# A change to a kernel

A Trainium2 kernel in raw Bass. Each change is traced through the code before it is run; then its result is given, and at the end why.

## The inputs

The reference program's inputs, by name, type and shape:

~~~text
L0_attn_x: float32 [2, 1024, 128]
L0_attn_W_q: float32 [128, 128]
L0_attn_W_k: float32 [128, 128]
L0_attn_W_v: float32 [128, 128]
L0_attn_W_o: float32 [128, 128]
L0_ffn_ln_gamma: float32 [128]
L0_ffn_ln_beta: float32 [128]
L0_ffn_fc1_q: int32 [128, 512]
L0_ffn_fc1_scales: float32 [1, 512]
L0_ffn_fc1_bias: float32 [512]
L0_ffn_fc2_q: int32 [512, 128]
L0_ffn_fc2_scales: float32 [4, 128]
L0_ffn_fc2_bias: float32 [128]
L1_attn_ln_gamma: float32 [128]
L1_attn_ln_beta: float32 [128]
L1_attn_Wq: float32 [128, 128]
L1_attn_bq: float32 [128]
L1_attn_Wk: float32 [128, 128]
L1_attn_bk: float32 [128]
L1_attn_Wv: float32 [128, 128]
L1_attn_bv: float32 [128]
L1_attn_Wo: float32 [128, 128]
L1_attn_bo: float32 [128]
L1_attn_mu: float32 [1, 1, 1, 1]
L1_ffn_w_gate: int32 [384, 128]
L1_ffn_w_up: int32 [384, 128]
L1_ffn_w_down: int32 [128, 384]
L2_attn_norm1_g: float32 [128]
L2_attn_norm1_b: float32 [128]
L2_attn_qkv_w: float32 [384, 128]
L2_attn_proj_w: float32 [128, 128]
L2_attn_proj_b: float32 [128]
L2_attn_norm2_g: float32 [128]
L2_attn_norm2_b: float32 [128]
L2_attn_fc1_w: float32 [512, 128]
L2_attn_fc1_b: float32 [512]
L2_attn_fc2_w: float32 [128, 512]
L2_attn_fc2_b: float32 [128]
L2_ffn_gate_w: float32 [16, 128]
L2_ffn_gate_bias: float32 [16]
L2_ffn_gate_proj: float32 [16, 176, 128]
L2_ffn_up_proj: float32 [16, 176, 128]
L2_ffn_down_proj: float32 [16, 128, 176]
L2_ffn_shared_gate_w: float32 [352, 128]
L2_ffn_shared_up_w: float32 [352, 128]
L2_ffn_shared_down_w: float32 [128, 352]
L3_attn_Wq: float32 [128, 128]
L3_attn_bq: float32 [128]
L3_attn_Wk: float32 [128, 128]
L3_attn_bk: float32 [128]
L3_attn_Wv: float32 [128, 128]
L3_attn_bv: float32 [128]
L3_attn_Wo: float32 [128, 128]
L3_attn_bo: float32 [128]
L3_ffn_Wr: float32 [128, 8]
L3_ffn_br: float32 [8]
L3_ffn_W1: float32 [8, 128, 512]
L3_ffn_b1: float32 [8, 512]
L3_ffn_W2: float32 [8, 512, 128]
L3_ffn_b2: float32 [8, 128]
~~~

## The kernel

This version passes the check below. Parts that the changes do not touch are left out, as marked.

~~~python
import concourse.bass as bass
from concourse import mybir
from contextlib import ExitStack
F32 = mybir.dt.float32
BF16 = mybir.dt.bfloat16
F32R = mybir.dt.float32r
I32 = mybir.dt.int32
ALU = mybir.AluOpType
ACT = mybir.ActivationFunctionType
AX = mybir.AxisListType
P = 128
D = 128
B = 2
S = 1024
TOK = B * S
NT = TOK // P
CH = 512
NC = TOK // CH
# ... lines 19 to 23 left out
KT = S // P
# ... lines 25 to 38 left out
R2 = 25
HID2 = E2 * I2
NARENA = 32768
PIECES = (0, 3584, 14784, 23552, NARENA, NARENA + TOK)
E3, F3 = 8, 512
# ... lines 44 to 51 left out
def sandwich(nc, x, w, cols, rows, rope, fc1q, fc2q, s2row, l1int, l2fc, r2w, r2b, moe2,
             r3b, moe3a, moe3b, consts, out):
    ctx = ExitStack()
    with ctx:
# ... lines 56 to 92 left out
        NMX, NBX = sb("NMX", [P, NT]), sb("NBX", [P, NT])
# ... lines 94 to 96 left out
        PS = ctx.enter_context(nc.psum_tensor("PS", [P, 8 * CH], F32))
        def bank(i, a=0, b=CH):
            return PS[:, i * CH + a:i * CH + b]
# ... lines 100 to 106 left out
        def chunk(buf, c):
            if isinstance(c, int):
                return buf[:, c * CH:(c + 1) * CH]
            return buf[:, bass.ds(c * CH, CH)]
        def col(name, n=0):
            return C[:, COLS[name] + n:COLS[name] + n + 1]
# ... lines 113 to 118 left out
        hR = rounded(NARENA, TOK)
# ... lines 120 to 145 left out
        v_own = sem("v_own")
# ... lines 147 to 149 left out
        x_var, x_scale, x_sum = sem("x_var"), sem("x_scale"), sem("x_sum")
# ... lines 151 to 157 left out
        class Own:
# ... lines 159 to 163 left out
            def wait(self):
                self.eng.wait_ge(self.s, self.n)
            def link(self, ins):
                self.mark(ins)
                self.wait()
        class Edge:
# ... lines 170 to 180 left out
            def n_y(self, c):
                return self.count(c, lambda e: e.norm_y)
# ... lines 183 to 193 left out
            def wait_y(self, eng, c):
                eng.wait_ge(self.y, c + 1 if self.inner else self.n_y(c))
# ... lines 196 to 208 left out
        def dve_y(dve, own, e, c):
            e.wait_y(dve, c)
            if e.add is not None:
                own.wait()
                own.link(dve.scalar_tensor_tensor(out=chunk(XH, c), in0=bank(e.y_at[c]), scalar=e.add,
                                                  in1=chunk(XH, c), op0=ALU.mult, op1=ALU.add))
            dve_stats(dve, own, STY, MVY[:, e.slot], e.y_tile, c).then_inc(y_var, 1)
        def dve_x(dve, own, e, c):
            if e.norm_y:
                dve.wait_ge(y_root, e.n_y(c))
                for t in tiles(c):
                    ins = dve.scalar_tensor_tensor(out=tile(X, t), in0=e.y_tile(t), scalar=RSY[:, e.slot, t:t + 1],
                                                   in1=tile(X, t), op0=ALU.mult, op1=ALU.add)
                ins.then_inc(x_sum, 1)
                dve.wait_ge(x_sum, e.n_y(c))
            elif e.inner:
                e.wait_y(dve, c)
                own.wait()
                own.link(dve.tensor_tensor(chunk(XH, c), chunk(XH, c), bank(e.y_at[c]), ALU.add))
            else:
                dve.wait_ge(x_in[c], 16)
            if e.turn:
                dve_stats(dve, own, STX, MVX, lambda t: tile(e.stream(), t), c).then_inc(x_var, 1)
# ... lines 232 to 244 left out
        def dve_edge(dve, own, e, before=lambda c: None):
# ... lines 246 to 254 left out
        def pool_y(own, e, c):
            pool, k = own.eng, four(c)
            pool.wait_ge(y_var, e.n_y(c))
            own.link(pool.tensor_scalar(VEY[:, k], MVY[:, e.slot, k, 1], 1.0, EPS, ALU.mult, ALU.add))
            pool.tensor_tensor(RSY[:, e.slot, k], VEY[:, k], ROOT[:, k], ALU.pow).then_inc(y_root, 1)
        def pool_x(own, e, c):
            pool, k = own.eng, four(c)
            a, b = (1.0, EPS) if e.eps2 is None else (1.0 + EPS2[e.eps2], EPS * EPS2[e.eps2])
            pool.wait_ge(x_var, e.n_x(c))
            own.mark(pool.tensor_scalar(NMX[:, k], MVX[:, k, 0], -1.0, None, ALU.mult))
            own.link(pool.tensor_scalar(VEX[:, k], MVX[:, k, 1], a, b, ALU.mult, ALU.add))
            own.link(pool.tensor_tensor(RSX[:, k], VEX[:, k], ROOT[:, k], ALU.pow))
            if c in e.pool_apply:
                for t in tiles(c):
                    ins = pool.tensor_scalar(tile(XN, t), tile(e.stream(), t), NMX[:, t:t + 1], RSX[:, t:t + 1],
                                             ALU.add, ALU.mult)
                ins.then_inc(xn_ready, 1)
            else:
                pool.tensor_tensor(NBX[:, k], NMX[:, k], RSX[:, k], ALU.mult).then_inc(x_scale, 1)
# ... lines 274 to 285 left out
        def act_apply(act, e, c):
            act.wait_ge(x_scale, e.n_scale(c))
            for t in tiles(c):
                ins = act.activation(tile(XN, t), tile(e.stream(), t), ACT.Identity, scale=RSX[:, t:t + 1],
                                     bias=NBX[:, t:t + 1])
# ... lines 291 to 326 left out
        A = {}
        def sems(L, names):
            for nm in names.split():
                A[L, nm] = sem(f"L{L}_{nm}")
# ... lines 331 to 518 left out
        def pe_y(pe, t, pairs, bias, at=4 * CH, ready=None):
# ... lines 520 to 527 left out
        def act_attention_end(act, L, at, chunks=(2, 3)):
            for c in chunks:
                act.wait_ge(A[L, "aT"], c + 1)
                act.activation(chunk(hT, c), bank(at[c - 2]), ACT.Copy).then_inc(A[L, "aTs"], 1)
# ... lines 532 to 721 left out
        def dve_beside_attend0(dve, own, g, s):
            e = edges[1]
            if g == 6 and s in (10, 11):
                c = s - 10
                dve.wait_ge(A[0, "aT"], c + 1)
                dve.tensor_copy(chunk(hT, c), bank(2 * c + 1)).then_inc(A[0, "aTs"], 1)
# ... lines 728 to 736 left out
            if g == 7 and s in (9, 10):
                c = s - 9
                dve.wait_ge(xt_ready, e.n_x(c))
                dve.tensor_scalar(chunk(hT, c), bank(e.t_at[c]), e.scale, e.bias, ALU.mult, ALU.add).then_inc(h_ready, 1)
# ... lines 741 to 837 left out
        def pe_tile(pe, n, j):
# ... lines 839 to 846 left out
            for f in range(a, b):
                kt, h = divmod(f, HG)
                r = slice(64 * (h % 2), 64 * (h % 2) + rows)
# ... lines 850 to 865 left out
        def pe_keep_clock_before(pe, count):
            pe.wait_ge(x_sum, edges[2].n_y(2))
# ... lines 868 to 930 left out
        def dve_beside_gated(dve, own, hf):
# ... lines 932 to 936 left out
            if hf == 9:
                for c in range(QH):
                    dve.wait_ge(A[1, "aT"], c + 1)
                    dve.tensor_copy(chunk(hT, c), bank(7)).then_inc(A[1, "aTs"], 1)
            if hf in (10, 11):
                dve_y(dve, own, edges[3], hf - 10)
                dve_x(dve, own, edges[3], hf - 10)
            if hf == 12:
                for c in range(QH):
                    dve.wait_ge(xt_ready, edges[3].n_x(c))
                    dve.tensor_copy(chunk(hT, c), bank(7)).then_inc(h_ready, 1)
# ... lines 948 to 998 left out
        def dve_mu_rows(dve, own):
            t, p0, r1, p1, r2 = MU1[:, 0:1], MUP[:, 0:1], MU1[:, 1:2], MUP[:, 1:2], MU1[:, 2:3]
            own.link(dve.tensor_scalar(t, col("mu"), -1.0 / SCORE_SCALE, None, ALU.mult))
# ... lines 1002 to 1017 left out
        def pool_values1(pool, own):
            for g in range(NG):
# ... lines 1020 to 1024 left out
                if g in (5, 6):
                    pool_y(own, edges[3], g - 5)
                    pool_x(own, edges[3], g - 5)
# ... lines 1028 to 1056 left out
        MG = arena(3584, R2 * P)
        MU = arena(6784, R2 * P)
        MD = arena(9984, R2 * P)
# ... lines 1060 to 1064 left out
        MGH, MUH = rounded(14784, R2 * P), rounded(14784 + R2 * P, R2 * P)
        MDH = rounded(0, R2 * P)
        MGL, MUL, MDL = [rounded(3584 + R2 * P * i, R2 * P) for i in range(3)]
        M3AH, M3BH = rounded(3584, E3 * F3), rounded(3584 + E3 * F3, E3 * F3)
        M3AL, M3BL = rounded(14784, E3 * F3), rounded(14784 + E3 * F3, E3 * F3)
        HTL = {5: rounded(14784 + 2 * R2 * P, TOK), 7: rounded(28672, TOK)}
# ... lines 1071 to 1082 left out
        def sp_late(sp):
# ... lines 1084 to 1090 left out
            last = R2 * (NC - 1)
            early = {}
            for part, e0, e1 in ((3, 0, 2), (4, 2, 4), (5, 4, E3)):
                k = slice(e0 * F3, e1 * F3)
                gm = SHARED5 - (-e1 * F3 // P)
                um = SHARED5 - (-(18880 - 17984 + e1 * F3) // P)
                early.setdefault(min(gm, R2) if part < 5 else R2, []).append(("gm", part, M3A[:, k], moe3a[:, k]))
                early.setdefault(min(um, R2), []).append(("um", part, M3B[:, k], moe3b[:, k]))
# ... lines 1099 to 1103 left out
            for c in range(NC):
                for r in range(SHARED5, R2):
                    sp_weights5(sp, c, r)
                    if (c, r) == (1, SHARED5 + 6):
                        sp_weights_out5(sp, 1)
                    if c == NC - 1 and r >= SHARED5 + 4:
                        sp_experts7(r - 4)
            for r in range(R2 - 4, R2 + 1):
                sp_experts7(r)
            sp.wait_ge(A[5, "um"], N5)
            sp_weights_out7(sp, 0)
            sp.wait_ge(A[5, "p"], N5)
# ... lines 1116 to 1122 left out
        def ffn_sems(n):
            for nm in ("f_w", "f_mm", "f_act"):
                A[n, nm] = sem(f"S{n}_{nm}")
# ... lines 1126 to 1132 left out
        def pe_ffn_unit(pe, n, w1, u):
            if u >= 2:
                pe.wait_ge(A[n, "f_act"], u - 1)
            c, m = divmod(u, 4)
            pe.matmul(bank(FB[n][u % 2]), w1[:, m * P:m * P + P], chunk(hT, c), start=True, stop=True)\
              .then_inc(A[n, "f_mm"], 1)
        def pe_ffn_down(pe, n, w2, hid, bias, c):
            pe.wait_ge(A[n, "f_act"], 4 * c + 4)
            for i in range(TPC):
                pe_y(pe, TPC * c + i, [(hid[c % 2][:, m, i * P:i * P + P], w2[:, m * D:m * D + D])
                                       for m in range(4)], bias)
        def act_ffn(act, n, c, hid, func, scale, bias):
            if c >= 2:
                act.wait_ge(y_ready, YB[n] + c - 1)
            for u in range(4 * c, 4 * c + 4):
                act_ffn_unit(act, n, u, hid, func, scale, bias)
        def act_ffn_unit(act, n, u, hid, func, scale, bias):
            c, m = divmod(u, 4)
            act.wait_ge(A[n, "f_mm"], u + 1)
            act.activation(hid[c % 2][:, m, :], bank(FB[n][m % 2]), func, bias=bias(m),
# ... lines 1153 to 1158 left out
        for nm in ("w", "gm", "mm", "sg", "mul"):
# ... lines 1160 to 1163 left out
        def pe_glu_gate(pe, n):
            c, m = divmod(n, M3)
            pe.wait_ge(h_ready, edges[3].n_x(c))
            if n:
                pe.wait_ge(A[3, "sg"], n)
            pe.matmul(bank(2), LF[:, m * P:m * P + P], chunk(hT, c), start=True, stop=True)\
              .then_inc(A[3, "gm"], 1)
        def pe_glu_up(pe, n):
            c, m = divmod(n, M3)
            if n:
                pe.wait_ge(A[3, "mul"], n)
            pe.matmul(bank(3), LF[:, 384 + m * P:384 + m * P + P], chunk(hT, c),
# ... lines 1176 to 1181 left out
        def act_glu(act, n):
# ... lines 1183 to 1185 left out
            act.activation(SG3[n % 2], bank(2), ACT.Silu).then_inc(A[3, "sg"], 1)
        def dve_glu(dve, n):
            c, m = divmod(n, M3)
            dve.wait_ge(A[3, "sg"], n + 1)
# ... lines 1190 to 1199 left out
        VF = work(6144, NT * 130).rearrange("p (t e) -> p t e", e=130)
# ... lines 1201 to 1210 left out
        def pe_feature(pe, c, i):
# ... lines 1212 to 1215 left out
            elif i == 2:
                pe.wait_ge(x_sum, edges[4].n_y(c + 1))
            elif c == QH:
                pe.wait_ge(A[4, "o"], 3 + i)
            if i == 0:
                ins = pe.matmul(job_bank(c, i), W[:, WM["q2"], :], chunk(hT, c), start=True, stop=True)
# ... lines 1222 to 1427 left out
        def dve_feature(dve, own, c, i):
            j = 3 * c + i
            src, t1, t2 = job_bank(c, i), T1[j % 2], T2[j % 2]
            dst = chunk(QFT, c)
# ... lines 1432 to 1444 left out
        def act_linear_turned(act, c):
            act.wait_ge(A[4, "aT"], c + 1)
            act.activation(chunk(hT, c), bank(c % 2), ACT.Copy).then_inc(A[4, "aTs"], 1)
        def act_first_between(act):
            e1, e2 = edges[1], edges[2]
            def silu(u):
                act_ffn_unit(act, 1, u, HID0, ACT.Silu, lambda m: col("s1", m), lambda m: col("fb1", m))
# ... lines 1452 to 1492 left out
            act.wait_ge(x_sum, e2.n_y(1))
# ... lines 1494 to 1498 left out
        def act_between(act):
            e3, e4, e4b, e5 = edges[3], edges[4], edges["4b"], edges[5]
            def gelu(u):
                act_ffn_unit(act, 4, u, HID4, ACT.Gelu, None, lambda m: col("fb2", m))
# ... lines 1503 to 1594 left out
        def pe_lin_features(pe, c, part):
            if part == 0:
# ... lines 1597 to 1599 left out
                pe.matmul(bank(6), W[:, WM["q3"], :], chunk(hT, c), start=True, stop=True).then_inc(A[6, "mm"], 1)
# ... lines 1601 to 1608 left out
        def act_lin_features(act, c, part):
            if part == 0:
# ... lines 1611 to 1614 left out
                act.activation(TA6[0], bank(6), ACT.Exp, bias=col("bq3"))
                act.activation(TA6[1], bank(6), ACT.Relu, bias=col("bq3")).then_inc(A[6, "exp"], 1)
# ... lines 1617 to 1627 left out
        def dve_lin_features(dve, c, part):
            b = c % QH
            if part == 0:
                dve.wait_ge(A[6, "exp"], 3 * c + 1)
                if c == 2:
                    dve.wait_ge(A[7, "htl"], 2)
# ... lines 1634 to 1662 left out
        def act_lin_out(act, b):
            for c in range(QH * b, QH * b + QH):
                act.wait_ge(A[6, "aT"], c + 1)
                act.activation(chunk(hT, c), bank(6 + c % QH), ACT.Copy).then_inc(A[6, "aTs"], 1)
        def dve_top_k(dve, own, vals, e, k, sel, best, tmp, nt=NT):
            a, b, c = tmp
            for t in range(nt):
                ins = dve.max(best[:, t, :], vals[:, t, :])
            own.link(ins)
            kth = best[:, :, k - 1:k].broadcast_to([P, nt, e])
# ... lines 1673 to 1688 stand in the diff
        def dve_bf16_parts(dve, own, src, dst, rest, e):
            own.link(dve.tensor_copy(dst[:, :, 0, 0:e], src))
            own.link(dve.tensor_tensor(rest, src, dst[:, :, 0, 0:e], ALU.subtract))
            own.link(dve.tensor_copy(dst[:, :, 1, 0:e], rest))
            return dve.tensor_tensor(dst[:, :, 2, 0:e], rest, dst[:, :, 1, 0:e], ALU.subtract)
        def grid(at, e):
            return work(at, NT * e).rearrange("p (t e) -> p t e", e=e)
        for n in (5, 7):
            for nm in ("lg", "sc", "sc2", "cw", "cwT", "cwTs") if n == 7 else ("lg", "sc", "cw", "cwT", "cwTs", "wx"):
                A[n, nm] = sem(f"S{n}_{nm}")
        CW5 = work(7168, NT * E2).rearrange("p (t e) -> p t e", e=E2)
# ... lines 1700 to 1727 left out
        def owners(r):
            k = ORDER5[r]
            cuts = [(e, max(k * P, e * I2), min(k * P + P, e * I2 + I2)) for e in range(E2)]
            return [(e, slice(a - k * P, z - k * P)) for e, a, z in cuts if a < z]
# ... lines 1732 to 1735 left out
        def sp_weights5(sp, c, r):
            n = weighted(R2 * c + r)
            slot = n % len(WB5)
            if n >= len(WB5):
                k, j = divmod(n - len(WB5), R2 - SHARED5)
                sp.wait_ge(A[5, "p"], R2 * k + SHARED5 + j + 1)
# ... lines 1742 to 1744 left out
        def weights_landed5(c, r):
            n = weighted(R2 * c + r)
            done = [(k, j) for k in range(NC) for j in range(SHARED5, R2)][0:n + 1]
            return n % len(WB5), 16 * sum(len(owners(j)) for m, (k, j) in enumerate(done) if m % len(WB5) == n % len(WB5))
        def dve_clear5(dve, own):
            own.mark(dve.memset(SCAN5, 1.0))
            own.wait()
# ... lines 1752 to 1758 left out
        def dve_route5_a(dve, own, b):
            top1, top2, low, best, gs, gr = G5
            pair = CMP5[0].rearrange("p t g k -> p (t g k)")
            hi, lo = [pair[:, 64 * i:64 * i + 64].rearrange("p (n j) -> p n j", j=2) for i in range(2)]
# ... lines 1763 to 1768 left out
            own.link(dve.tensor_tensor(lo, v[:, :, 0:2], v[:, :, 2:4], ALU.min))
            dve.tensor_tensor(flat[0], hi[:, :, 0], hi[:, :, 1], ALU.max)
            dve.tensor_tensor(flat[1], hi[:, :, 0], hi[:, :, 1], ALU.min)
            own.link(dve.tensor_tensor(flat[2], lo[:, :, 0], lo[:, :, 1], ALU.max))
            own.link(dve.tensor_tensor(best, top2, low, ALU.max))
            own.link(dve.tensor_tensor(gs, top1, best, ALU.add))
# ... lines 1775 to 1793 left out
        def dve_route5_c(dve, own, b):
            own.wait()
# ... lines 1796 to 1806 left out
        def dve_route5_d(dve, own, b):
            own.wait()
# ... lines 1809 to 1813 left out
        for nm in ("htl", "w", "w_own", "gm", "um", "sg", "t", "p", "hi", "h", "dm", "ot"):
# ... lines 1815 to 1821 left out
        for nm in ("htl", "w", "w_own"):
# ... lines 1823 to 1829 left out
        SHARED5 = 3
# ... lines 1831 to 1833 left out
        def weighted(i):
            c, r = divmod(i, R2)
            return (R2 - SHARED5) * c + max(0, r - SHARED5)
        def pool_split5(pool, m, k):
            raw, hi, rest = dict(g=(MG, MGH, MGL), u=(MU, MUH, MUL), d=(MD, MDH, MDL))[m]
            at = slice(k * RP * P, (k + 1) * RP * P)
# ... lines 1840 to 1844 left out
        def pool_rest_of_h(pool, n, c):
            pool.wait_ge(h_ready, edges[n].n_x(c))
            pool.tensor_tensor(chunk(HTL[n], c), chunk(XH, c), chunk(hR, c).bitcast(F32), ALU.subtract)\
                .then_inc(A[n, "htl"], 1)
        def pe_parts(pe, dst, w, x, start, stop):
            pe.matmul(dst, w[0], x[0], start=start, stop=False)
            pe.matmul(dst, w[0], x[1], start=False, stop=False)
            return pe.matmul(dst, w[1], x[0], start=False, stop=stop)
# ... lines 1853 to 1861 left out
            ins.then_inc(y_ready, 1)
        N5 = R2 * NC
# ... lines 1864 to 1870 stand in the diff
            eng.wait_ge(A[5, "sg"], i + 1)
            eng.wait_ge(w5_in[slot], landed)
            eng.tensor_tensor(WB5[slot], SG5[i % 2], WB5[slot], ALU.mult).then_inc(A[5, "t"], 1)
        def pe_moe5(pe):
            def down(i):
                c, r = divmod(i, R2)
# ... lines 1877 to 1883 left out
                k = slice(ORDER5[r] * D, ORDER5[r] * D + D)
                pe_hidden_parts(pe, bank(5), (MDH[:, k], MDL[:, k]), (HD5[i % LAG5], HL5[i % LAG5]),
                                r == 0, r == R2 - 1, A[5, "h"], i + 1).then_inc(A[5, "dm"], 1)
            def gate(i):
                c, r = divmod(i, R2)
                k = slice(ORDER5[r] * P, ORDER5[r] * P + P)
                if r == 0:
                    pe.wait_ge(A[5, "htl"], c + 1)
                pe_split5(pe, c, r, "g")
                if i >= 2:
                    pe.wait_ge(A[5, "sg"], i - 1)
                pe_parts(pe, bank(i % 2), (MGH[:, k], MGL[:, k]), (chunk(hR, c), chunk(HTL[5], c)),
                         True, True).then_inc(A[5, "gm"], 1)
            gate(0)
            for i in range(N5):
                c, r = divmod(i, R2)
                x = (chunk(hR, c), chunk(HTL[5], c))
                k = slice(ORDER5[r] * P, ORDER5[r] * P + P)
                if i + 1 < N5:
# ... lines 1903 to 1908 left out
                pe_parts(pe, up_bank5(i), (MUH[:, k], MUL[:, k]), x, True, True).then_inc(A[5, "um"], 1)
                if i >= LAG5:
# ... lines 1911 to 1916 stand in the diff
                pe_turn_weights5(pe, 0)
            if c == 0 and r == 5:
# ... lines 1919 to 1929 left out
            if c and r == (11 if c == 3 else 4):
                if c == 1:
                    pe.wait_ge(A[5, "cwTs"], 2)
                if c == 3:
                    pe.wait_ge(A[7, "lgs"], 2)
# ... lines 1935 to 1941 stand in the diff
            if c in (1, 2) and r == 17:
                pe_lin_features(pe, c - 1, 1)
# ... lines 1944 to 1952 left out
                pe_turn_x(pe, edges[7], 1)
            if c == 3 and r == 9:
# ... lines 1955 to 1961 stand in the diff
                act.wait_ge(A[5, "p"], i + 1)
                if i >= LAG5:
                    act.wait_ge(A[5, "dm"], i - LAG5 + 1)
                act.activation(HD5[i % LAG5], up_bank5(i), ACT.Copy).then_inc(A[5, "hi"], 1)
            def out(c):
                act.wait_ge(A[5, "dm"], R2 * c + R2)
                act.activation(chunk(OT5, c), bank(5), ACT.Copy).then_inc(A[5, "ot"], 1)
            def gate(i):
                act.wait_ge(A[5, "gm"], i + 1)
                if i >= 2 and (i - 2) % R2 < SHARED5:
# ... lines 1972 to 1974 left out
                act.activation(SG5[i % 2], bank(i % 2), ACT.Silu).then_inc(A[5, "sg"], 1)
            gate(0)
            for i in range(N5):
                c, r = divmod(i, R2)
                if i:
                    upper(i - 1)
                if i + 1 < N5:
                    gate(i + 1)
                if c and r == 2:
# ... lines 1984 to 1989 stand in the diff
                act_turn_weights5(act, 0)
            if c == 0 and r == 3:
# ... lines 1992 to 1997 left out
                act_turned(act, edges[5], 3)
            if c == 0 and r == 11:
# ... lines 2000 to 2008 stand in the diff
            if c in (1, 2) and r == 14:
                act_lin_features(act, c - 1, 0)
# ... lines 2011 to 2015 left out
                act_turned(act, edges[7], 0)
            if c == 3 and r == 9:
# ... lines 2018 to 2026 stand in the diff
                dve.wait_ge(A[5, "hi"], i + 1)
                dve.tensor_tensor(HL5[i % LAG5], up_bank5(i), HD5[i % LAG5].bitcast(F32), ALU.subtract)\
                   .then_inc(A[5, "h"], 1)
            for i in range(N5):
                c, r = divmod(i, R2)
                if i:
                    rest(i - 1)
                if r >= SHARED5:
                    dve.wait_ge(A[5, "t"], weighted(i + 1))
                    gate = WB5[weighted(i) % len(WB5)]
                else:
                    dve.wait_ge(A[5, "sg"], i + 1)
# ... lines 2039 to 2041 left out
                c1, r1 = divmod(i + 1, R2)
                if i + 1 < N5 and r1 >= SHARED5 and not gate_on_pool5(c1, r1):
                    gate5(dve, i + 1)
                dve_beside_moe5(dve, own, c, r)
            rest(N5 - 1)
        def dve_beside_moe5(dve, own, c, r):
            if c == 0 and r == 0:
                dve_x(dve, own, edges[5], 2)
            if c == 0 and r == 1:
                dve_x(dve, own, edges[5], 3)
# ... lines 2052 to 2055 left out
            if c == 0 and r == 18:
                dve_route5_c(dve, own, 1)
            if c == 0 and r == 21:
# ... lines 2059 to 2065 stand in the diff
            if c in (1, 2) and r == 18:
                dve_lin_features(dve, c - 1, 1)
            if c == 2 and r == 20:
                dve_lin_kv(dve, 0)
            if c == 3 and r == 0:
                dve_y(dve, own, edges[7], 0)
            if c == 3 and r == 1:
                dve_y(dve, own, edges[7], 1)
            if c == 3 and r == 2:
                dve_x(dve, own, edges[7], 0)
            if c == 3 and r == 3:
                dve_x(dve, own, edges[7], 1)
            if c == 3 and r == 10:
                dve_logits7(dve, 0)
                dve_logits7(dve, 1)
            if c == 3 and r == 11:
                dve_route7_a(dve, own, 0)
# ... lines 2083 to 2090 stand in the diff
                c, r = divmod(i, R2)
                if gate_on_pool5(c, r):
                    if not gate_on_pool5(c, r - 1) and i > SHARED5:
                        pool.wait_ge(A[5, "t"], weighted(i))
                    gate5(pool, i)
                pool_beside_moe5(pw, c, r)
# ... lines 2097 to 2103 stand in the diff
            if c == 3 and r in (3, 4):
                pool_x(pw, edges[7], r - 3)
        def pool_from_moe5(pool, pw):
            pool.wait_ge(late_in[3], 16 * N_LATE[3])
            pool_split7(pool, 0)
            pool_rest_of_h(pool, 7, 0)
# ... lines 2110 to 2118 stand in the diff
                pool_split7(pool, e)
            for c in range(2, 4):
                pool_y(pw, edges[7], c)
            for c in range(2, 4):
                pool_x(pw, edges[7], c)
# ... lines 2124 to 2127 left out
        def pool_split7(pool, e):
            k = slice(e * F3, e * F3 + F3)
            pool_split_weights(pool, 7, 2 * e, M3A[:, k], M3AH[:, k], M3AL[:, k])
            pool_split_weights(pool, 7, 2 * e + 1, M3B[:, k], M3BH[:, k], M3BL[:, k])
        for nm in ("hm", "ge", "hi", "lo", "w2", "ye", "ca", "cb", "cc", "acc", "lgs"):
            A[7, nm] = sem(f"S7_{nm}")
        LAG7 = 4
        RING7 = LAG7 + 1
        HM7 = (0, 1, 2, 5)
        GE7 = [spare[:, 512 * i:512 * i + 512] for i in range(4)] + [arena(2560, 512)]
        HG7 = [rounded(512 * i, 512) for i in range(RING7)]
# ... lines 2139 to 2144 left out
        M7 = E3 * 4
        N7 = M7 * NC
# ... lines 2147 to 2149 left out
        SC7, SEL7, U7, V7, W7_, BEST7, MX7 = [grid7(i, E3) for i in range(6)] + [grid7(6, 2)]
# ... lines 2151 to 2156 left out
        def dve_logits7(dve, c):
            dve.wait_ge(A[7, "lg"], c + 1)
            k = slice(c % QH * TPC, c % QH * TPC + TPC)
            dve.tensor_tensor(SC7[:, k], bank(6 + c % QH, 0, TPC * E3).rearrange("p (t e) -> p t e", e=E3),
                              R3B.unsqueeze(1).broadcast_to([P, TPC, E3]), ALU.add).then_inc(A[7, "lgs"], 1)
        def dve_route7_a(dve, own, b):
            dve.wait_ge(A[7, "lgs"], QH * b + QH)
            own.link(dve.tensor_reduce(out=MX7[:, :, 0:1], in_=SC7, axis=AX.X, op=ALU.max))
            dve.tensor_tensor(SC7, SC7, MX7[:, :, 0:1].broadcast_to([P, KT, E3]), ALU.subtract)\
               .then_inc(A[7, "sc"], 1)
        def dve_route7_b(dve, own, b):
            dve.wait_ge(A[7, "sc2"], 2 * b + 1)
            own.link(dve.tensor_reduce(out=MX7[:, :, 0:1], in_=SC7, axis=AX.X, op=ALU.add))
# ... lines 2170 to 2177 stand in the diff
            dve.wait_ge(A[7, "sc2"], 2 * b + 2)
            own.link(dve.tensor_tensor(SEL7, SEL7, SC7, ALU.mult))
            own.link(dve.tensor_reduce(out=MX7[:, :, 0:1], in_=SEL7, axis=AX.X, op=ALU.add))
            own.link(dve.reciprocal(MX7[:, :, 1:2], MX7[:, :, 0:1]))
            for h in range(QH):
                k = slice(h * TPC, h * TPC + TPC)
                ins = dve.tensor_tensor(CW7[b][:, :, h], SEL7[:, k], MX7[:, k, 1:2].broadcast_to([P, TPC, E3]), ALU.mult)
            ins.then_inc(A[7, "cw"], 1)
        def act_route7(act, b, i):
            flat = SC7.rearrange("p t e -> p (t e)")
# ... lines 2188 to 2209 left out
        def weights_landed7(n):
            slot = n % len(WB7)
            stage5 = [len(owners(j)) for k in range(NC) for j in range(SHARED5, R2)][SEM7[slot]::len(WB5)]
            return w5_in[SEM7[slot]], 16 * (sum(stage5) + n // len(WB7) + 1)
# ... lines 2214 to 2220 stand in the diff
                n, k = divmod(i, 4)
                m = i % M7
                pe.wait_ge(A[7, "hi"], i + 1)
# ... lines 2224 to 2227 left out
                        pe.wait_ge(A[7, "w"], 2 * n + 2)
                at = slice(m * D, m * D + D)
                pe_hidden_parts(pe, bank(3 + n % 2), (M3BH[:, at], M3BL[:, at]), (HG7[i % RING7], HL7[i % RING7]),
# ... lines 2231 to 2252 stand in the diff
            if c == 0 and m == 11:
                pe.wait_ge(A[6, "vf"], 5)
                pe_turn_x(pe, edges[6], 3)
# ... lines 2256 to 2276 left out
                pe_turn_y(pe, edges["end"], 0, ACC7, A[7, "acc"], summed(E3 - 1))
            if c == 2 and m == 18:
                pe_turn_y(pe, edges["end"], 1, ACC7, A[7, "acc"], summed(2 * E3 - 1))
# ... lines 2280 to 2293 stand in the diff
                    if n >= RING7:
                        act.wait_ge(A[7, "w2"], n - RING7 + 1)
                    act.activation(HG7[n % RING7], GE7[n % RING7], ACT.Copy).then_inc(A[7, "hi"], 1)
                if i % 4 == 0 and 8 <= i:
# ... lines 2298 to 2301 left out
                    act.activation(YE7[n % 2], bank(3 + n % 2), ACT.Identity, bias=col("eb2", n % E3))\
                       .then_inc(A[7, "ye"], 1)
                act_beside_moe7(act, c, m)
        def act_beside_moe7(act, c, m):
# ... lines 2306 to 2323 left out
            if c == 1 and m == 25:
                act_route7(act, 1, 1)
# ... lines 2326 to 2333 stand in the diff
                    dve.wait_ge(A[7, "ye"], n + 1)
                    if n:
# ... lines 2336 to 2343 left out
                elif k == 2:
# ... lines 2345 to 2348 left out
                    dst = chunk(ACC7, c) if e == 0 else CC7
                    dve.tensor_tensor(dst, CB7, WB7[n % len(WB7)], ALU.mult).then_inc(A[7, "cc"], 1)
                elif e:
                    dve.wait_ge(A[7, "cc"], n + 1)
                    dve.tensor_tensor(chunk(ACC7, c), chunk(ACC7, c), CC7, ALU.add).then_inc(A[7, "acc"], 1)
            for i in range(N7 + 9):
                c, m = divmod(i, M7)
                if i < N7:
                    dve.wait_ge(A[7, "hi"], i + 1)
                    if i >= RING7:
                        dve.wait_ge(A[7, "w2"], i - RING7 + 1)
                    k = i % RING7
                    dve.tensor_tensor(HL7[k], GE7[k], HG7[k].bitcast(F32), ALU.subtract).then_inc(A[7, "lo"], 1)
# ... lines 2362 to 2365 left out
        def dve_end(dve, own, c):
            dve_y(dve, own, edges["end"], c)
# ... lines 2368 to 2373 stand in the diff
                dve_lin_features(dve, 2, 1)
            if c == 0 and m == 16:
# ... lines 2376 to 2380 left out
            if c == 1 and m == 1:
                dve_y(dve, own, edges[7], 2)
                dve_y(dve, own, edges[7], 3)
            if c == 1 and m == 3:
                dve_x(dve, own, edges[7], 2)
            if c == 1 and m == 5:
                dve_x(dve, own, edges[7], 3)
            if c == 1 and m == 17:
                dve_logits7(dve, 2)
                dve_logits7(dve, 3)
            if c == 1 and m == 18:
# ... lines 2392 to 2397 stand in the diff
                dve_route7_c(dve, own, 1)
            if c == 2 and m == 16:
                dve_y(dve, own, edges["end"], 0)
            if c == 2 and m == 18:
                dve_x(dve, own, edges["end"], 0)
                dve_shift(dve, own, 0)
            if c == 2 and m == 20:
                dve_y(dve, own, edges["end"], 1)
            if c == 2 and m == 22:
                dve_x(dve, own, edges["end"], 1)
                dve_shift(dve, own, 1)
            if c == 3 and m == 16:
                dve_y(dve, own, edges["end"], 2)
            if c == 3 and m == 18:
                dve_x(dve, own, edges["end"], 2)
                dve_shift(dve, own, 2)
        edges = {0: Edge(0, t_at=(0, 1, 2, 3)),
                 1: Edge(1, 0, y_ready, y_at=(1, 3, 6, 7), t_at=(1, 3, 0, 2), pool_apply=(0, 1), eps2=1, keep=True, scale=col("g0"), bias=col("b0")),
                 2: Edge(2, 1, y_ready, t_at=(0, 2, 0, 2), add=0.5, eps2=2, scale=col("g1"), bias=col("bb1")),
                 3: Edge(3, 2, y_ready, y_at=(7, 7, 6, 7), t_at=(7, 7, 0, 1), pool_apply=(0, 1)),
                 4: Edge(4, 3, y_ready, eps2=1, keep=True, scale=col("g2a"), bias=col("b2a")),
                 "4b": Edge("4b", None, A[4, "pj"], inner=True, scale=col("g2b"), bias=col("b2b")),
# ... lines 2420 to 2427 left out
        def dve_first_between(dve, own):
            e1, e2 = edges[1], edges[2]
            dve_y(dve, own, e1, 2)
            dve_x(dve, own, e1, 2)
            dve_y(dve, own, e1, 3)
            dve_x(dve, own, e1, 3)
            dve_keep(dve, own, e1, 2)
            dve_y(dve, own, e2, 0)
            dve_y(dve, own, e2, 1)
            dve_x(dve, own, e2, 0)
            dve_x(dve, own, e2, 1)
            dve_y(dve, own, e2, 2)
            dve_keep(dve, own, e1, 3)
            dve_x(dve, own, e2, 2)
# ... lines 2442 to 2449 left out
            dve_y(dve, own, e2, 3)
            dve_x(dve, own, e2, 3)
        def dve_between(dve, own):
# ... lines 2453 to 2460 left out
            dve_y(dve, own, e3, 2)
            dve_glu(dve, 3)
            dve_x(dve, own, e3, 2)
            dve_y(dve, own, e3, 3)
            dve_glu(dve, 4)
            dve_y(dve, own, e4, 0)
            dve_glu(dve, 5)
            dve_x(dve, own, e3, 3)
            dve_glu(dve, 6)
            dve_x(dve, own, e4, 0)
            dve_glu(dve, 7)
            dve_y(dve, own, e4, 1)
            dve_glu(dve, 8)
            dve_glu(dve, 9)
            dve_x(dve, own, e4, 1)
            dve_glu(dve, 10)
            dve_y(dve, own, e4, 2)
            dve_glu(dve, 11)
            dve_keep(dve, own, e4, 0)
            dve_x(dve, own, e4, 2)
            dve_y(dve, own, e4, 3)
# ... lines 2482 to 2488 left out
            dve_x(dve, own, e4, 3)
# ... lines 2490 to 2498 left out
            dve_x(dve, own, e4b, 0)
# ... lines 2500 to 2503 left out
            dve_x(dve, own, e4b, 1)
# ... lines 2505 to 2510 left out
            dve_x(dve, own, e4b, 2)
            dve_keep(dve, own, e4, 3)
            dve_clear5(dve, own)
            dve_x(dve, own, e4b, 3)
            dve_y(dve, own, e5, 0)
            dve_x(dve, own, e5, 0)
            dve_y(dve, own, e5, 1)
            dve_x(dve, own, e5, 1)
            late(dve, 2)
            dve_y(dve, own, e5, 2)
# ... lines 2521 to 2524 left out
            dve_y(dve, own, e5, 3)
        def pool_first_between(pw):
# ... lines 2527 to 2529 left out
            pool_x(pw, e1, 0)
            pool_x(pw, e1, 1)
# ... lines 2532 to 2534 left out
            pool_x(pw, e1, 2)
            pool_y(pw, e1, 3)
            pool_keep(pw, 2)
            pool_x(pw, e1, 3)
            pool_y(pw, e2, 0)
            pool_y(pw, e2, 1)
            pool_x(pw, e2, 0)
            pool_keep(pw, 3)
            pool_x(pw, e2, 1)
            pool_y(pw, e2, 2)
            pool_x(pw, e2, 2)
            pool_y(pw, e2, 3)
            pool_x(pw, e2, 3)
        def pool_between(pool, pw):
            e3, e4, e4b, e5 = edges[3], edges[4], edges["4b"], edges[5]
            pool_y(pw, e3, 2)
            pool_x(pw, e3, 2)
            pool_y(pw, e3, 3)
            pool_y(pw, e4, 0)
            pool_x(pw, e3, 3)
            pool_x(pw, e4, 0)
# ... lines 2556 to 2560 left out
            pool_x(pw, e4, 1)
# ... lines 2562 to 2566 left out
            pool_x(pw, e4, 2)
            pool_split5(pool, *SPLITS5[4])
            pool_x(pw, e4, 3)
# ... lines 2570 to 2572 left out
            pool_x(pw, e4b, 0)
            pool_split5(pool, *SPLITS5[6])
            pool_x(pw, e4b, 1)
            pool_split5(pool, *SPLITS5[7])
            pool_split5(pool, *SPLITS5[8])
            pool_x(pw, e4b, 2)
            pool_x(pw, e4b, 3)
            pool_y(pw, e5, 0)
            pool_split5(pool, *SPLITS5[9])
            pool_x(pw, e5, 0)
            pool_y(pw, e5, 1)
            pool_x(pw, e5, 1)
# ... lines 2585 to 2589 left out
            pool_x(pw, e5, 2)
            pool_x(pw, e5, 3)
# ... lines 2592 to 2594 left out
        def _(sp):
            xv = x.rearrange("b (k p) d -> p (b k) d", p=P)
            Xv = X[:, :].rearrange("p (t d) -> p t d", d=D)
            for c in range(NC):
                k = slice(c * TPC, c * TPC + TPC)
# ... lines 2600 to 2612 left out
            for c in range(NC):
                k = slice(c * TPC, c * TPC + TPC)
# ... lines 2615 to 2618 left out
        def _(pool):
# ... lines 2620 to 2652 left out
        def _(pe):
# ... lines 2654 to 2667 left out
        def _(act):
# ... lines 2669 to 2683 left out
        def _(dve):
# ... lines 2685 to 2700 left out
def layout(inputs):
# ... lines 2702 to 2750 left out
    pad = np.zeros((R2 * P - HID2 - I2 * NS2, D), np.float32)
# ... lines 2752 to 2762 left out
def kernel(**inputs):
# ... lines 2764 to 2770 left out
    for name in ORDER:
        if name not in laid:
            args.append(None)
# ... lines 2774 to 2776 left out
        args.append(nc.dram_tensor(f"in_{name}", a.shape, _mybir.dt.from_np(a.dtype), kind="ExternalInput").ap())
    for i, (shape, dtype) in enumerate(_OUTS):
        dt = _mybir.dt.from_np(_np.dtype(dtype))
        args.append(nc.dram_tensor(f"out_{i}", shape, dt, kind="ExternalOutput").ap())
# ... lines 2781 to 2783 left out
~~~

## The check

Each version is built for the chip and then run in the instruction-level simulator with its race detector on. The run must end, and the outputs must be finite and agree with the reference within bounds. A version can fail by a data race, a semaphore race, a deadlock, NaN or inf, wrong values, a read of memory that it has not written, or a refusal by the build. The simulator fills memory that was never written with NaN and refuses most reads of bytes that still belong to an earlier tile.

## Change 1, to the kernel above

~~~diff
--- before.py
+++ after.py
@@ -1673,16 +1673,24 @@
             dve.tensor_tensor(sel, vals, kth, ALU.is_gt)
             own.link(dve.tensor_tensor(a, vals, kth, ALU.is_equal))
             own.mark(dve.tensor_reduce(out=best[:, :, 7:8], in_=sel, axis=AX.X, op=ALU.add))
-        def dve_top_k_ties(dve, own, vals, e, k, sel, best, tmp, nt=NT):
+        def tie_sums(e, tmp):
             a, b, c = tmp
+            src, dst, n, steps = a, b, 1, []
+            while n < e:
+                steps.append((n, src, dst))
+                src, dst = dst, (c if dst is b else b)
+                n *= 2
+            return steps, src, dst
+        def dve_top_k_rank_ties(dve, own, e, k, best, tmp):
             own.wait()
             own.link(dve.tensor_scalar(best[:, :, 7:8], best[:, :, 7:8], -1.0, float(k), ALU.mult, ALU.add))
-            src, dst, n = a, b, 1
-            while n < e:
+            for n, src, dst in tie_sums(e, tmp)[0]:
                 dve.tensor_copy(dst[:, :, 0:n], src[:, :, 0:n])
                 own.link(dve.tensor_tensor(dst[:, :, n:e], src[:, :, n:e], src[:, :, 0:e - n], ALU.add))
-                src, dst = dst, (c if dst is b else b)
-                n *= 2
+        def dve_top_k_take_ties(dve, own, e, sel, best, tmp, nt):
+            a = tmp[0]
+            _, src, dst = tie_sums(e, tmp)
+            own.wait()
             own.link(dve.tensor_tensor(dst, src, best[:, :, 7:8].broadcast_to([P, nt, e]), ALU.is_le))
             own.link(dve.tensor_tensor(dst, dst, a, ALU.mult))
             own.link(dve.tensor_tensor(sel, sel, dst, ALU.add))
@@ -1864,7 +1872,7 @@
         def up_bank5(i):
             return bank(2 + i % 3)
         def gate_on_pool5(c, r):
-            return r >= SHARED5 and (12 if c == 0 else 0) <= r < (18 if c == NC - 1 else R2)
+            return r >= SHARED5 and (12 if c == 0 else 0) <= r < (21 if c == NC - 1 else R2)
         def gate5(eng, i):
             c, r = divmod(i, R2)
             slot, landed = weights_landed5(c, r)
@@ -1911,6 +1919,9 @@
                     down(i - LAG5)
                 pe_beside_moe5(pe, c, r)
             for i in range(N5 - LAG5, N5):
+                if i == N5 - 1:
+                    pe.wait_ge(A[5, "sg"], N5)
+                    pe_up7(pe, 0)
                 down(i)
         def pe_beside_moe5(pe, c, r):
             if c == 0 and r == 2:
@@ -1935,7 +1946,7 @@
                 elif c == 2:
                     pe.wait_ge(A[6, "vf"], 2)
                 pe_turn_y(pe, edges[6], c - 1, OT5, A[5, "ot"], c)
-            if c and r == (20 if c == 3 else 11):
+            if c and r == (23 if c == 3 else 11):
                 pe_turn_x(pe, edges[6], c - 1)
             if c in (1, 2) and r == 13:
                 pe_lin_features(pe, c - 1, 0)
@@ -1955,7 +1966,7 @@
                 pe_logits7(pe, 0)
             if c == 3 and r == 10:
                 pe_logits7(pe, 1)
-            if c == 3 and r == 21:
+            if c == 3 and r == 22:
                 pe_turn_weights7(pe, 0)
         def act_moe5(act):
             def upper(i):
@@ -1984,6 +1995,7 @@
                     out(c - 1)
                 act_beside_moe5(act, c, r)
             upper(N5 - 1)
+            act_gelu7(act, 0)
             out(NC - 1)
         def act_beside_moe5(act, c, r):
             if c == 0 and r == 0:
@@ -2000,9 +2012,9 @@
                 act_scores5(act, 1)
             if c == 1 and r == 1:
                 act_turn_weights5(act, 1)
-            if c and r == (17 if c == 3 else 9):
+            if c and r == (20 if c == 3 else 9):
                 act_apply(act, edges[6], c - 1)
-            if c and r == (21 if c == 3 else 12):
+            if c and r == (24 if c == 3 else 12):
                 act_turned(act, edges[6], c - 1)
             if c == 3 and r in (5, 6):
                 act_apply(act, edges[7], r - 5)
@@ -2018,9 +2030,9 @@
                 act_turned(act, edges[7], 1)
             if c == 3 and r == 13:
                 act_route7(act, 0, 0)
-            if c == 3 and r == 16:
+            if c == 3 and r == 17:
                 act_route7(act, 0, 1)
-            if c == 3 and r == 22:
+            if c == 3 and r == 23:
                 act_turn_weights7(act, 0)
         def dve_moe5(dve, own):
             def rest(i):
@@ -2059,7 +2071,7 @@
                 dve_route5_d(dve, own, 1)
             if c and r == (12 if c == 3 else 5):
                 dve_y(dve, own, edges[6], c - 1)
-            if c and r == (14 if c == 3 else 6):
+            if c and r == (17 if c == 3 else 6):
                 dve_x(dve, own, edges[6], c - 1)
             if c in (1, 2) and r == 15:
                 dve_lin_features(dve, c - 1, 0)
@@ -2083,8 +2095,10 @@
             if c == 3 and r == 13:
                 dve_route7_b(dve, own, 0)
             if c == 3 and r == 15:
+                dve_route7_ties(dve, own)
+            if c == 3 and r == 16:
                 dve_route7_b2(dve, own, 0)
-            if c == 3 and r == 17:
+            if c == 3 and r == 19:
                 dve_route7_c(dve, own, 0)
         def pool_moe5(pool, pw):
             for i in range(N5):
@@ -2097,7 +2111,7 @@
         def pool_beside_moe5(pw, c, r):
             if c and r == (13 if c == 3 else 6):
                 pool_y(pw, edges[6], c - 1)
-            if c and r == (15 if c == 3 else 7):
+            if c and r == (18 if c == 3 else 7):
                 pool_x(pw, edges[6], c - 1)
             if c == 3 and r in (1, 2):
                 pool_y(pw, edges[7], r - 1)
@@ -2110,9 +2124,9 @@
             pool_rest_of_h(pool, 7, 1)
             pool_split7(pool, 1)
             pool_y(pw, edges[6], 3)
-            pool_x(pw, edges[6], 3)
             pool.wait_ge(late_in[4], 16 * N_LATE[4])
             pool_split7(pool, 2)
+            pool_x(pw, edges[6], 3)
             pool_split7(pool, 3)
             pool.wait_ge(late_in[5], 16 * N_LATE[5])
             for e in range(4, E3):
@@ -2170,8 +2184,10 @@
             own.link(dve.reciprocal(MX7[:, :, 1:2], MX7[:, :, 0:1]))
             own.link(dve.tensor_tensor(SC7, SC7, MX7[:, :, 1:2].broadcast_to([P, KT, E3]), ALU.mult))
             dve_top_k(dve, own, SC7, E3, 2, SEL7, BEST7, (U7, V7, W7_), KT)
+        def dve_route7_ties(dve, own):
+            dve_top_k_rank_ties(dve, own, E3, 2, BEST7, (U7, V7, W7_))
         def dve_route7_b2(dve, own, b):
-            dve_top_k_ties(dve, own, SC7, E3, 2, SEL7, BEST7, (U7, V7, W7_), KT)
+            dve_top_k_take_ties(dve, own, E3, SEL7, BEST7, (U7, V7, W7_), KT)
             dve.tensor_tensor(SC7, SC7, BEST7[:, :, 0:1].broadcast_to([P, KT, E3]), ALU.subtract)\
                .then_inc(A[7, "sc"], 1)
         def dve_route7_c(dve, own, b):
@@ -2214,7 +2230,19 @@
         def summed(n):
             c, e = divmod(n, E3)
             return (E3 - 1) * c + e
+        def pe_up7(pe, i):
+            c, m = divmod(i, M7)
+            if m == 0:
+                pe.wait_ge(A[7, "htl"], c + 1)
+            if c == 0 and m % 4 == 0:
+                pe.wait_ge(A[7, "w"], m // 2 + 1)
+            if i >= len(HM7):
+                pe.wait_ge(A[7, "ge"], i - len(HM7) + 1)
+            at = slice(m * P, m * P + P)
+            pe_parts(pe, bank(HM7[i % len(HM7)]), (M3AH[:, at], M3AL[:, at]), (chunk(hR, c), chunk(HTL[7], c)),
+                     True, True).then_inc(A[7, "hm"], 1)
         def pe_moe7(pe):
+            pe_up7(pe, 1)
             pe.wait_ge(A[7, "cwTs"], 1)
             pe_turn_y(pe, edges[6], 3, OT5, A[5, "ot"], NC)
             def second(i):
@@ -2231,22 +2259,15 @@
                                 k == 0, k == 3, A[7, "lo"], i + 1).then_inc(A[7, "w2"], 1)
             for i in range(N7 + LAG7):
                 c, m = divmod(i, M7)
-                if i < N7:
-                    if m == 0:
-                        pe.wait_ge(A[7, "htl"], c + 1)
-                    if c == 0 and m % 4 == 0:
-                        pe.wait_ge(A[7, "w"], m // 2 + 1)
-                    if i >= len(HM7):
-                        pe.wait_ge(A[7, "ge"], i - len(HM7) + 1)
-                    at = slice(m * P, m * P + P)
-                    pe_parts(pe, bank(HM7[i % len(HM7)]), (M3AH[:, at], M3AL[:, at]), (chunk(hR, c), chunk(HTL[7], c)),
-                             True, True).then_inc(A[7, "hm"], 1)
+                if 2 <= i < N7:
+                    pe_up7(pe, i)
                 if LAG7 <= i < N7 + LAG7:
                     second(i - LAG7)
                 pe_beside_moe7(pe, c, m)
             pe_turn_y(pe, edges["end"], 3, ACC7, A[7, "acc"], summed(E3 * NC - 1))
         def pe_beside_moe7(pe, c, m):
             if c == 0 and m == 4:
+                pe.wait_ge(x_sum, edges[6].n_y(3))
                 pe_lin_features(pe, 2, 0)
             if c == 0 and m == 9:
                 pe_lin_features(pe, 2, 1)
@@ -2280,14 +2301,16 @@
             if c == 3 and m == 14:
                 pe.wait_ge(x_sum, edges["end"].n_y(0))
                 pe_turn_y(pe, edges["end"], 2, ACC7, A[7, "acc"], summed(3 * E3 - 1))
+        def act_gelu7(act, i):
+            act.wait_ge(A[7, "hm"], i + 1)
+            if i >= RING7:
+                act.wait_ge(A[7, "lo"], i - RING7 + 1)
+            act.activation(GE7[i % RING7], bank(HM7[i % len(HM7)]), ACT.Gelu, bias=col("eb1", i % M7)).then_inc(A[7, "ge"], 1)
         def act_moe7(act):
             for i in range(N7 + 5):
                 c, m = divmod(i, M7)
-                if i < N7:
-                    act.wait_ge(A[7, "hm"], i + 1)
-                    if i >= RING7:
-                        act.wait_ge(A[7, "lo"], i - RING7 + 1)
-                    act.activation(GE7[i % RING7], bank(HM7[i % len(HM7)]), ACT.Gelu, bias=col("eb1", m)).then_inc(A[7, "ge"], 1)
+                if 1 <= i < N7:
+                    act_gelu7(act, i)
                 if 1 <= i < N7 + 1:
                     n = i - 1
                     act.wait_ge(A[7, "ge"], n + 1)
@@ -2326,8 +2349,6 @@
             if c == 1 and m == 31:
                 act_turn_weights7(act, 1)
         def dve_moe7(dve, own):
-            dve_y(dve, own, edges[6], 3)
-            dve_x(dve, own, edges[6], 3)
             def station(n, k):
                 c, e = divmod(n, E3)
                 if k == 0:
@@ -2368,6 +2389,10 @@
             dve_x(dve, own, edges["end"], c)
             dve_shift(dve, own, c)
         def dve_beside_moe7(dve, own, c, m):
+            if c == 0 and m == 0:
+                dve_y(dve, own, edges[6], 3)
+            if c == 0 and m == 3:
+                dve_x(dve, own, edges[6], 3)
             if c == 0 and m == 7:
                 dve_lin_features(dve, 2, 0)
             if c == 0 and m == 11:
@@ -2392,6 +2417,8 @@
                 dve_route7_a(dve, own, 1)
             if c == 1 and m == 21:
                 dve_route7_b(dve, own, 1)
+            if c == 1 and m == 22:
+                dve_route7_ties(dve, own)
             if c == 1 and m == 23:
                 dve_route7_b2(dve, own, 1)
             if c == 1 and m == 27:
~~~

### Trace

1. Hunks in order.
- 1673: `dve_top_k_ties` becomes `tie_sums`, `dve_top_k_rank_ties` and `dve_top_k_take_ties`.
- 1864: `gate_on_pool5` bound for the last chunk goes 18 → 21.
- 1911: `pe_up7(pe, 0)` is issued before the last `down`, behind `sg` ≥ N5.
- 1935/1955: PE `pe_turn_x(edges[6], 2)` r 20 → 23; `pe_turn_weights7` 21 → 22.
- 1984: `act_gelu7(act, 0)` goes before `out(NC - 1)`.
- 2000/2018: ACT apply 17 → 20, turned 21 → 24, route 16 → 17, weights 22 → 23.
- 2059/2083: DVE `dve_x(edges[6], 2)` 14 → 17; ties at 15, b2 at 16, c 17 → 19.
- 2097/2110: Pool `pool_x(edges[6], 2)` 15 → 18; `pool_x(edges[6], 3)` after `pool_split7(2)`.
- 2170: `dve_route7_ties` is added.
- 2214/2231: `pe_up7` is factored out; trip 1 goes before the turn; an `x_sum` wait is added at m 4.
- 2280: `act_gelu7` is factored out.
- 2326/2368/2392: DVE `edges[6]` chunk 3 moves to m 0 and m 3; ties at m 22.

2. Tie arithmetic, e = 8. `tie_sums` yields (1,a,b), (2,b,c), (4,c,b), then returns src = b, dst = c. The old loop ended with the same pair. `take_ties` compares b with the remaining count, writes c, multiplies by a, and a was never overwritten. Every operand form is one the old function used on DVE. Does the remaining count survive between r 15 and r 16? BEST7 column 7 is written by rank and read by take; b2 reads column 0. U7 and V7 now live across one step, as U7 already did between b and b2. Both halves begin with `own.wait()`. Any caller of the old name would have to sit in unprinted code; the printed ones are all replaced.

3. Gate handover. In c = 3, r 18, 19 and 20 go to Pool and r 21 to 24 to DVE. At r 20 DVE first executes `dve.wait_ge(A[5, "t"], weighted(i + 1))`, so Pool's last increment has landed before `gate5(dve, i + 1)` raises `t` for r 21. The two incrementers stay ordered.

4. Chunk 2 of edge 6. DVE r 12 `dve_y`, Pool r 13 `pool_y`, DVE r 17 `dve_x`, Pool r 18 `pool_x`, ACT r 20 apply, PE r 23 turn, ACT r 24 turned. Does Pool at 18 block something DVE needs at 17? `gate5(pool, 17)` is already issued, and r 18's gate precedes `pool_x`. ACT's r 20 wait needs Pool r 18, whose gate needs `sg` for r 18, issued by ACT at r 17. R2 = 25, so r 24 exists. Edge 7 chunks 0 and 1 (r 2 to 9) still precede it on every queue, so the counts of `x_sum`, `x_scale` and `h_ready` keep their order.

5. Routing order. DVE b2 at 16 raises `sc`; ACT route at 17 raises `sc2`; DVE c at 19 waits for it and raises `cw`; PE turns weights at 22; ACT copies at 23. Each waiter sits at a later trip than its producer. PE now turns weights before turning edge 6 chunk 2, reversing the old order. Could both use one bank? The `cwTs` wait before `pe_turn_y(edges[6], 3)` ties the weights' bank to the y turn, not plainly to the x turn. `dve_x` at 17 still precedes c at 19 on DVE, so `cw` still covers the y reads. The x-turn bank and the bodies of both turns are left out.

6. Early `pe_up7(pe, 0)`, bank `HM7[0]` = 0. The last gates are i = 98 (bank 0) and i = 99 (bank 1). `pe.wait_ge(A[5, "sg"], N5)` means 100 Silus are done; ACT is strict FIFO in the Trainium skill's TensorE page, so both banks are read out. Trip 1 takes bank 1 under the same wait. Trip 2 takes bank 2 = `up_bank5(99)`, behind `down(99)`, whose helper is passed `A[5, "h"], i + 1` = 100. Trip 3 takes bank 5, behind the turn that names `A[5, "ot"]` at NC. The open group in bank 5 is in another zero region, so `start=True` in bank 0 leaves its bits alone.

7. Can that early trip deadlock? It needs `htl` ≥ 1 and `w` ≥ 1. Pool does `late_in[3]`, `pool_split7(0)`, `pool_rest_of_h(pool, 7, 0)` with no printed wait on `dm`. Expert 0's halves cover 3584–4096, 7680–8192, 14784–15296 and 18880–19392: MGL, MUL, MGH, MUH, whose last readers (`gm` and `um` 100) are issued before the tail `down(99)`. MDL begins at 9984, so nothing here must wait for that `down`. The inside of `pool_split_weights` is unprinted.

8. ACT tail: upper(99), gelu 0, out(3). PE issues hm 1 before `down(99)`, so gelu 0 finishes without `dm`; then `dm` 100 releases out. Destination `GE7[0]` is `spare[:, 0:512]`. Before, `out` had waited `dm` 100 first; now DVE `rest(99)` and PE `down(99)` may still read HD5 and HL5. Whether `spare` shares those bytes is not printed. The next writes are safe: `HG7[0]` lies in MDH (0–3200), and comes after `out` waited for `dm` 100.

9. Start of stage 7. ACT skips gelu at i = 0; at i = 1 gelu 1 needs hm 2, issued by PE before its turn. Then `hi` 1 releases DVE m 0, which does `dve_y(edges[6], 3)` after PE's turn. Pool's `pool_y` follows split 1; `y_root` releases `dve_x` at DVE m 3.

10. New PE wait at m 4. `x_sum` needs DVE m 3, hence `hi` 4, made by ACT at i = 4 after gelu 4, needing hm 5. `pe_up7(pe, 4)` is issued before `pe_beside_moe7` in that trip and needs `w` ≥ 3, from split 1, which Pool does before `pool_y`. `second(0)` needs only hi and lo of 1. No cycle. The wait replaces the old protection of the y bank against `pe_lin_features(pe, 2, 0)`.

11. Pool's later waits. `pool_x(edges[6], 3)` follows split 2, so PE trip 8 (`w` ≥ 5) is already fed; trip 12 (`w` ≥ 7) needs split 3, after DVE m 3. Chunk 3 is applied on Pool, inside `pool_x(edges[6], 3)`, so no ACT apply of it can block. PE's turn of that chunk is at m 11.

12. `act_gelu7` uses `i % M7`, equal to the former m. `pe_up7` runs for 0, 1, then 2 ≤ i < N7: each once, in order.

13. Forecast: pass. The riskiest new access is PE's write of bank 0 before the last `down`, closed by `pe.wait_ge(A[5, "sg"], N5)`. What remains open is `spare` against HD5/HL5 and the swapped turns' banks; a race would be the likeliest failure.

Verdict before the run: it passes the check (chance of passing: 70 in 100).

### Result

The version passed the check. It also gave the right result on a Trainium2 chip.

## Why change 1 passed

A near version failed with a data race:

~~~text
PsumBankConflict: PSUM bank conflict (core 0): PE WRITE(PS) and the earlier DVE READ(PS) both use PSUM bank 6, partitions 0-31, and nothing orders them: the earlier instruction is DVE instruction #1578 and engine PE is only synchronized with DVE instructions through #1574.
Prior Instruction I-17609 : DVE BNStats out=[dt.float32@STY_set+90:[[96, 128], [1, 6]]] in=[dt.float32@PS_set+3456:[[4096, 128], [1, 128]]]  update:S[v_own]++1
[cut]
~~~

From that version to this one:

~~~diff
--- before.py
+++ after.py
@@ -2268,4 +2268,5 @@
         def pe_beside_moe7(pe, c, m):
             if c == 0 and m == 4:
+                pe.wait_ge(x_sum, edges[6].n_y(3))
                 pe_lin_features(pe, 2, 0)
             if c == 0 and m == 9:
~~~

The easiest place to break was moving chunk 3 of `edges[6]` from the head of `dve_moe7` into trips m 0 and m 3.

Before the change, `dve_y` and `dve_x` preceded every `A[7, "lo"]` increment on DVE. PE at m 4 runs `second(0)`, whose helper is passed `A[7, "lo"], i + 1`, so lo 1 likely covered those reads (the helper's body is left out). Now lo 1 is issued before `dve_y` in m 0 and covers neither read.

`pe_lin_features(pe, 2, 0)` then issues a matmul into `bank(6)`. The near version lacked only the `x_sum` wait. Its message names DVE BNStats at PS+3456 = 6 × 512 + 384, the fourth tile in bank 6, with PE synchronized only through #1574 and the read at #1578. The PE write is likely that matmul; its instruction is not shown.

`pe.wait_ge(x_sum, edges[6].n_y(3))` closes it. The last `scalar_tensor_tensor` of `dve_x`, its last read of the y tiles, raises `x_sum`, after a wait for `y_root`, which Pool raises after `y_var` from the statistics. So both kinds of read of the bank are covered.

The message states the conflict. The PSUM page agrees: a TensorE write and a VectorE read in one bank and quadrant at once collide, and the hardware does not arbitrate.

The trace in hindsight. Step 10 decided it: "The wait replaces the old protection of the y bank", and the chain it recounts holds: m 3 needs hi 4, hi 4 follows gelu 4, gelu 4 needs hm 5, and trip 4 needs w ≥ 3.

One phrase there is too strong: "`second(0)` needs only hi and lo of 1". `second` also prints `pe.wait_ge(A[7, "w"], 2 * n + 2)`, w ≥ 2 for n = 0, under an unprinted condition; the earlier w ≥ 3 already meets it.

The near version's message confirms that the y tile lies in bank 6. The pass settles, for the simulator, the doubts on `spare` and the swapped turns; steps 5, 7, 8 and 11 rested partly on left-out lines.

To carry over. When a consumer's PSUM reads move behind a semaphore increment that used to follow them, check each later TensorE write to that bank for a wait that covers the moved reads, including the last of them.
